# A change to a kernel

A Trainium2 kernel in Tile for eight cores. Each change is traced through the code before it is run; then its result is given, and at the end why.

## The inputs

From the reference program:

~~~python
kernel_name = 'mk_adaln_d1_jaxref_r4_b65933'
~~~

The reference program's inputs, by name, type and shape, before any split over the cores:

~~~text
L0_attn_x: bfloat16 [1, 2048, 512]
L0_attn_Wq: bfloat16 [512, 512]
L0_attn_Wk: bfloat16 [128, 512]
L0_attn_Wv: bfloat16 [128, 512]
L0_attn_Wo: bfloat16 [512, 512]
L0_ffn_router_w: bfloat16 [512, 64]
L0_ffn_router_bias: bfloat16 [64]
L0_ffn_wg: bfloat16 [64, 512, 128]
L0_ffn_wu: bfloat16 [64, 512, 128]
L0_ffn_wd: bfloat16 [64, 128, 512]
L0_ffn_swg: bfloat16 [2, 512, 512]
L0_ffn_swu: bfloat16 [2, 512, 512]
L0_ffn_swd: bfloat16 [2, 512, 512]
L0_c: bfloat16 [1, 512]
L0_wmod: bfloat16 [512, 3072]
~~~

## The kernel

This version passes the check below. Parts that the changes do not touch are left out, as marked.

~~~python
import contextlib
import numpy as np
import ml_dtypes
import concourse.bass as bass
import concourse.tile as tile
from concourse import mybir
BF = mybir.dt.bfloat16
F32 = mybir.dt.float32
F16 = mybir.dt.float16
I32 = mybir.dt.int32
ACT = mybir.ActivationFunctionType
OP = mybir.AluOpType
AX = mybir.AxisListType
NCORE = 8
NEG = -1.0e30
W = 16
X = 8
NX = 8 * X
XU = X
WX = 4
BIG = 1024.0
GROUPS = [list(range(8))]
def input_shard_spec():
    return {}
def _tables():
    bf = ml_dtypes.bfloat16
    p = np.arange(128)
    ident = np.eye(128, dtype=np.float32)
    upper = (p[:, None] < p[None, :]).astype(np.float32) + BIG * ident
    low = np.where(p[:, None] >= p[None, :] + 1, 0.0, NEG)
    diag = np.where(p[:, None] <= p[None, :], 0.0, NEG)
    delta = np.zeros((128, 4, 128), np.float32)
    for g in range(4):
        delta[p % 32 == g, g, :] = 1.0
    delta[p % 32 == 4] = 1.0
    rowadd = np.where(p % 32 == 4, NEG, 0.0)[:, None]
    j = p[None, :]
    mtri = np.concatenate([np.where(j <= p[:, None], 0.0, NEG), np.where(j > p[:, None], 0.0, NEG)], axis=1)
    shared = np.concatenate(
        [ident, upper, low, diag, delta.reshape(128, 512), np.ones((128, 32)), rowadd, mtri],
        axis=1,
    ).astype(bf)
    msink = np.full((8, 128, 2, 128), NEG, np.float32)
    ones = np.zeros((8, 128, 2, 128), np.float32)
    ones[:, p % 32 < 4] = 1.0
    for c in range(8):
        for qt in range(2):
            i = c * 256 + qt * 128 + p
            for s in range(4):
                v = s < i - 255
                for kv in range(4):
                    msink[c, 32 * kv + s, qt, v] = 0.0
    ones[0, p % 32 == 4, 1, :] = 1.0
    pw = np.zeros((8, 128, 8, X), np.float32)
    for c in range(8):
        pw[c, :, c, :] = 8.0 ** np.arange(X)
    keep = np.zeros((8, 128, 2), np.float32)
    keep[1:, :, 0] = 1.0
    keep[0, :, 1] = 1.0
    percore = np.concatenate(
        [msink.reshape(8, 128, 256), ones.reshape(8, 128, 256), keep, pw.reshape(8, 128, NX)],
        axis=2,
    ).astype(bf)
    iw = np.broadcast_to((BIG + np.arange(W))[:, None], (W, 64)).reshape(-1)
# ... lines 65 to 73 left out
def kernel(tc, ins, outs):
# ... lines 75 to 81 left out
    x = ins["L0_attn_x"]
    pid = nc.sync.partition_id()
    own = pid * 256
    mine = pid * 8
    halo = (pid * 256 + 1792) % 2048
    NT = (128 - W) // WX
    with (
        tc.sbuf_pool(name="cst", bufs=1) as cst,
        tc.sbuf_pool(name="wrk", bufs=1) as wrk,
# ... lines 91 to 93 left out
    ):
        att_scope = tc.sbuf_pool(name="att", bufs=1)
        att = att_scope.__enter__()
        def psA(name, dt=F32):
            n = 1024 if dt == F32 else 2048
            return ps.tile([128, n], dt, tag="A", bufs=2, name=name)
        def psB(name, dt=F32):
            n = 512 if dt == F32 else 1024
            return ps.tile([128, n], dt, tag="B", bufs=4, name=name)
        nc.scalar.preload_act_table_set("natural_log_exp_and_others")
        wkr = att.tile([128, 2, 512], BF, name="wkr")
        wqr = att.tile([128, 4, 512], BF, tag="wqr", name="wqr")
        wm = [att.tile([128, 4, 512], BF, name="wm%d" % j) for j in range(6)]
        wmd = ins["L0_wmod"][:, :].rearrange("(p k) n -> p k n", k=4)
        def load_wm(j):
            nc.sync.dma_start(out=wm[j][:], in_=wmd[:, :, j * 512 : (j + 1) * 512])
        xt = wrk.tile([128, 5, 512], BF, tag="xt", name="xt")
        nc.vector.memset(xt[0:32, 4, :], 0.0)
        cT = wrk.tile([128, 4], BF, name="cT")
        nc.scalar.dma_start(out=cT[:], in_=ins["L0_c"][0, :].rearrange("(p k) -> p k", k=4))
        csh = cst.tile([128, 1313], BF, name="csh")
        nc.scalar.dma_start(out=csh[:, 0:128], in_=d_shared[:, 0:128])
        nc.sync.dma_start(out=xt[:, 2:4, :], in_=x[0, bass.ds(own, 256), :].rearrange("(t p) d -> p t d", p=128))
        nc.sync.dma_start(out=xt[:, 0:2, :], in_=x[0, bass.ds(halo, 256), :].rearrange("(t p) d -> p t d", p=128))
        nc.scalar.dma_start(out=xt[0:4, 4, :], in_=x[0, 0:4, :])
        nc.scalar.dma_start(out=wkr[:, 0, :], in_=ins["L0_attn_Wk"][:, :])
        nc.scalar.dma_start(out=wkr[:, 1, :], in_=ins["L0_attn_Wv"][:, :])
        load_wm(0)
        load_wm(1)
        nc.sync.dma_start(out=wqr[:], in_=ins["L0_attn_Wq"][:, :].rearrange("(t p) c -> p t c", p=128))
        ident = csh[:, 0:128]
        upper = csh[:, 128:256]
# ... lines 126 to 130 left out
        cco = cst.tile([128, 514 + NX], BF, name="cco")
        nc.sync.dma_start(out=cco[:], in_=d_core[bass.ds(pid, 1), :, :].rearrange("o p n -> (o p) n"))
        nc.sync.dma_start(out=csh[:, 128:], in_=d_shared[:, 128:])
        msink = cco[:, 0:256].rearrange("p (t n) -> p t n", t=2)
        onesL = cco[:, 256:512].rearrange("p (t n) -> p t n", t=2)
        load_wm(2)
        load_wm(5)
        wor = att.tile([128, 4, 512], BF, name="wor")
        nc.sync.dma_start(out=wor[:], in_=ins["L0_attn_Wo"][:, :].rearrange("(t p) c -> p t c", p=128))
        load_wm(3)
        load_wm(4)
        wd = wrk.tile([128, 8, 512], BF, name="wd")
        nc.sync.dma_start(out=wd[:], in_=ins["L0_ffn_wd"][bass.ds(mine, 8), :, :].rearrange("e f d -> f e d"))
        rwb = wrk.tile([128, 4, 64], BF, name="rwb")
        nc.sync.dma_start(out=rwb[:], in_=ins["L0_ffn_router_w"][:, :].rearrange("(p k) e -> p k e", k=4))
        rbias = cst.tile([128, 64], BF, name="rbias")
        nc.sync.dma_start(out=rbias[:], in_=ins["L0_ffn_router_bias"][None, :].to_broadcast([128, 64]))
        chf = cst.tile([128, 1024 + NX * WX], F16, name="chf")
        nc.sync.dma_start(out=chf[:], in_=d_half[:, :])
        iota_w = chf[:, 0:1024]
        iota_x = chf[:, 1024:]
        ce = cst.tile([64, 64 + NX + NT + 1], F32, name="ce")
        nc.sync.dma_start(out=ce[:], in_=d_e64[:, :])
        blk = ce[:, 0:64]
        xc = ce[:, 64 : 64 + NX]
        thr = ce[:, 64 + NX : 64 + NX + NT]
        elc = ce[:, 64 + NX + NT :]
        swg = wrk.tile([128, 2, 4, 512], BF, tag="swg", name="swg")
        nc.sync.dma_start(out=swg[:], in_=ins["L0_ffn_swg"][:, :, :].rearrange("s (p k) h -> p s k h", k=4))
        swu = wrk.tile([128, 2, 4, 512], BF, tag="swu", name="swu")
        nc.sync.dma_start(out=swu[:], in_=ins["L0_ffn_swu"][:, :, :].rearrange("s (p k) h -> p s k h", k=4))
        wgu = wrk.tile([128, 8, 2, 512], BF, name="wgu")
        for t, wname in enumerate(("L0_ffn_wg", "L0_ffn_wu")):
            nc.sync.dma_start(
                out=wgu[:, :, t, :], in_=ins[wname][bass.ds(mine, 8), :, :].rearrange("e (p k) f -> p e (k f)", k=4)
            )
        swd = wrk.tile([128, 8, 512], BF, name="swd")
        nc.sync.dma_start(out=swd[:], in_=ins["L0_ffn_swd"][:, :, :].rearrange("s (j p) d -> p (s j) d", p=128))
        scopes.enter_context(
            tc.manual_schedule(
                engines={
                    mybir.EngineType.PE,
                    mybir.EngineType.Activation,
                    mybir.EngineType.DVE,
                    mybir.EngineType.Pool,
                }
            )
        )
        mx = [att.tile([128, 128], BF, name="mx%d" % q) for q in range(2)]
        for qt in range(2):
            nc.gpsimd.memset(mx[qt][:], 0.0)
        zero = cst.tile([128, 512], BF, name="zero")
        nc.vector.memset(zero[:], 0.0)
        warm = psA("warm")
        def fill(ap, n):
            for _ in range(n):
                nc.tensor.matmul(ap, lhsT=zero[:, 0:128], rhs=zero[:, 0 : ap.shape[-1]], start=True, stop=True)
        fill(warm[:, 0:512], 13)
        eps = cst.tile([128, 1], F32, name="eps")
        nc.vector.memset(eps[:], 1e-5)
        cf = wrk.tile([128, 4], F32, name="cf")
        nc.vector.tensor_copy(cf[:], cT[:])
        ex = wrk.tile([128, 4], F32, name="ex")
        nc.scalar.activation(ex[:], cf[:], ACT.Exp, scale=-1.0)
        nc.vector.tensor_scalar(out=ex[:], in0=ex[:], scalar1=1.0, scalar2=None, op0=OP.add)
        rc = wrk.tile([128, 4], F32, name="rc")
        nc.vector.reciprocal(rc[:], ex[:])
        sc = wrk.tile([128, 4], F32, name="sc")
        nc.vector.tensor_tensor(out=sc[:], in0=cf[:], in1=rc[:], op=OP.mult)
        shl = wrk.tile([128, 4, 2], BF, name="shl")
        nc.vector.tensor_copy(shl[:, :, 0], sc[:])
        nc.vector.tensor_tensor(out=shl[:, :, 1], in0=sc[:], in1=shl[:, :, 0], op=OP.subtract)
        def mod_mm(pm, n, j, strided):
            for ch in range(4):
                cols = slice(ch, 512, 4) if strided else slice(ch * 128, ch * 128 + 128)
                for k in range(4):
                    nc.tensor.matmul(
                        pm[:, 8 * n + 2 * ch : 8 * n + 2 * ch + 2],
                        lhsT=wm[j][:, k, cols],
                        rhs=shl[:, k, :],
                        start=(k == 0),
                        stop=(k == 3),
                    )
        def mod_sum(pm, n, name):
            r = wrk.tile([128, 4 * n], F32, name=name)
            nc.vector.tensor_reduce(
                out=r[:], in_=pm[:, 0 : 8 * n].rearrange("p (c t) -> p c t", t=2), axis=AX.X, op=OP.add
            )
            return r
        mv1 = wrk.tile([128, 5, 2], F32, name="mv1")
        rs1 = wrk.tile([128, 5], F32, name="rs1")
        xn = att.tile([128, 5, 512], BF, name="xn")
        def ln1_stats(t):
            st = rot.tile([128, 6], F32, name="st1", bufs=4)
            n = 32 if t == 4 else 128
            nc.vector.bn_stats(st[0:n], xt[0:n, t, :])
            nc.vector.bn_aggr(mv1[0:n, t, :], st[0:n])
        def ln1_rstd(a, b):
            lnv = rot.tile([128, 5], F32, name="lnv")
            n = 32 if a == 4 else 128
            nc.scalar.activation(lnv[0:n, a:b], mv1[0:n, a:b, 1], ACT.Ln, bias=eps[0:n])
            nc.scalar.activation(rs1[0:n, a:b], lnv[0:n, a:b], ACT.Exp, scale=-0.5)
        nb1 = wrk.tile([128, 5], F32, name="nb1")
        def ln1_norm_act(t):
            nc.vector.tensor_scalar(
                out=nb1[:, t : t + 1], in0=mv1[:, t, 0:1], scalar1=rs1[:, t : t + 1], scalar2=-1.0, op0=OP.mult, op1=OP.mult
            )
            nc.scalar.activation(xn[:, t, :], xt[:, t, :], ACT.Identity, scale=rs1[:, t : t + 1], bias=nb1[:, t : t + 1])
        def ln1_norm(t, eng):
            n = 32 if t == 4 else 128
            eng.tensor_scalar(
                out=xn[0:n, t, :], in0=xt[0:n, t, :], scalar1=mv1[0:n, t, 0:1], scalar2=rs1[0:n, t : t + 1],
                op0=OP.subtract, op1=OP.mult,
            )
        wqT = att.tile([128, 4, 512], BF, name="wqT")
        hT = att.tile([128, 4, 544], BF, name="hT")
        wkT = att.tile([128, 4, 2, 128], BF, name="wkT")
        def wk_transpose():
            pt = psA("pt_wk", BF)
            for hh in range(2):
                for c in range(4):
                    nc.tensor.transpose(pt[:, hh * 1024 + c * 128 : hh * 1024 + (c + 1) * 128], wkr[:, hh, c:512:4], ident)
            nc.scalar.activation(
                wkT[:].rearrange("p c h n -> p h c n"),
                pt[:].rearrange("p (h n) -> p h n", h=2)[:, :, 0:512].rearrange("p h (c n) -> p h c n", c=4),
                ACT.Copy,
            )
        ph = [psB("pt_h", BF) for c in range(4)]
        def h_transpose(t):
            n = 32 if t == 4 else 128
            for c in range(4):
                nc.tensor.transpose(ph[c][:, t * 128 : t * 128 + n], xn[0:n, t, c:512:4], ident[0:n, 0:n])
# ... lines 263 to 291 left out
        def wqT_copy(c):
            wo_ = wqT[:, c, :].rearrange("p (g v d) -> p g v d", g=4, v=4)
            wi_ = pwq[:, c * 512 : (c + 1) * 512].rearrange("p (v g d) -> p g v d", g=4, v=4)
            if c < 2:
                nc.scalar.activation(wo_, wi_, ACT.Copy)
            else:
                nc.vector.tensor_copy(wo_, wi_)
        ca = wrk.tile([128, 4], F32, name="ca")
        nc.vector.tensor_scalar(out=ca[:], in0=m1[:, 4:8], scalar1=1.0, scalar2=None, op0=OP.add)
        for c in range(4):
            if c % 2 == 0:
                nc.vector.tensor_scalar(
                    out=hT[:, c, :], in0=ph[c][:, 0:544], scalar1=ca[:, c : c + 1], scalar2=m1[:, c : c + 1], op0=OP.mult, op1=OP.add
                )
            else:
# ... lines 307 to 309 left out
        kT = att.tile([128, 544], BF, name="kT")
# ... lines 311 to 315 left out
        k0 = wrk.tile([128, 1], F32, name="k0")
        nc.vector.tensor_tensor(out=k0[:], in0=pk[:, 512:513], in1=cco[:, 513:514], op=OP.mult)
        nc.scalar.activation(kT[:, 256:512], pk[:, 256:512], ACT.Copy)
        keep = wrk.tile([128, 1], F32, name="keep")
        nc.gpsimd.tensor_copy(keep[:], cco[:, 512:513])
        for n0, n1 in ((0, 256), (512, 544)):
            nc.vector.tensor_scalar(out=kT[:, n0:n1], in0=pk[:, n0:n1], scalar1=keep[:], scalar2=k0[:], op0=OP.mult, op1=OP.add)
        qT = att.tile([128, 4, 256], BF, name="qT")
        for g2 in range(2):
# ... lines 325 to 340 left out
        V = att.tile([128, 5, 128], BF, name="V")
# ... lines 342 to 348 left out
        R = [att.tile([128, 512], BF, name="R%d" % q) for q in range(2)]
        pT = [att.tile([128, 3, 4, 512], BF, name="pT%d" % q) for q in range(2)]
        pTs = [att.tile([128, 512], BF, name="pTs%d" % q) for q in range(2)]
        x1 = wrk.tile([128, 2, 512], F32, name="x1")
        def max_unit(qt, u, fill=True):
# ... lines 354 to 356 left out
            def s_mm(c0, c1, k0, start, stop):
                for kk in range(2):
                    r = slice(32 * (2 * k2 + kk), 32 * (2 * k2 + kk) + 32)
                    nc.tensor.matmul(
                        pA[:, kk * 512 + c0 : kk * 512 + c1],
                        lhsT=qT[r, g, base : base + 128],
                        rhs=kT[r, k0 : k0 + c1 - c0],
                        start=start,
                        stop=stop,
                    )
# ... lines 367 to 384 left out
        def max_end(qt, k2):
            pt = psB("pt_m", BF)
            r = slice(64 * k2, 64 * k2 + 64)
            nc.tensor.transpose(pt[r, 0:128], mx[qt][:, r], ident)
            nc.vector.scalar_tensor_tensor(
                out=R[qt][r, :].rearrange("p (g q) -> p g q", g=4),
                in0=pt[r, None, 0:128].to_broadcast([64, 4, 128]),
                scalar=csh[r, 1056:1057],
                in1=delta[r, :].rearrange("p (g q) -> p g q", g=4),
                op0=OP.add,
                op1=OP.mult,
            )
        def exp_unit(qt, u, wide):
# ... lines 398 to 405 left out
            for kk in range(2):
                r = slice(32 * (2 * k2 + kk), 32 * (2 * k2 + kk) + 32)
                nc.tensor.matmul(os[kk], lhsT=kT[r, key : key + 128], rhs=qT[r, :, qt * 128 : (qt + 1) * 128], start=True, stop=False)
            for kk in range(2):
                r = slice(32 * (2 * k2 + kk), 32 * (2 * k2 + kk) + 32)
                nc.tensor.matmul(os[kk], lhsT=onesL[r, var, :], rhs=R[qt][r, :], start=False, stop=True)
            if wide:
# ... lines 413 to 423 left out
        def sink_unit(qt):
            pB = psB("pSs")
            for kv in range(4):
                r = slice(32 * kv, 32 * kv + 32)
                nc.tensor.matmul(
                    pB[r, :], lhsT=kT[r, 512:544], rhs=qT[r, :, qt * 128 : (qt + 1) * 128], start=True, stop=False
                )
            for kv in range(4):
                r = slice(32 * kv, 32 * kv + 32)
                nc.tensor.matmul(pB[r, :], lhsT=onesL[r, 0, 0:32], rhs=R[qt][r, :], start=False, stop=False)
            for kv in range(4):
                r = slice(32 * kv, 32 * kv + 32)
                nc.tensor.matmul(
                    pB[r, :], lhsT=ident[r, r], rhs=msink[r, qt, None, :].to_broadcast([32, 4, 128]), start=False, stop=True
                )
            nc.scalar.activation(pTs[qt][:], pB[:], ACT.Exp)
        YZ = {}
        def yz_alloc(qt):
            YZ[qt] = (psB("pY"), psB("pZ"))
        def yz_unit(qt, kb, first, last):
            pY, pZ = YZ[qt]
            for kv in range(4):
                r = slice(32 * kv, 32 * kv + 32)
                if kb < 3:
                    nc.tensor.matmul(pZ[r, :], lhsT=ones32, rhs=pT[qt][:, kb, kv, :], start=first, stop=last)
                else:
                    nc.tensor.matmul(pZ[r, :], lhsT=ones32[r, :], rhs=pTs[qt][r, :], start=first, stop=last)
            for kv in range(4):
                r = slice(32 * kv, 32 * kv + 32)
                if kb < 3:
                    nc.tensor.matmul(pY[r, :], lhsT=V[:, qt + kb, r], rhs=pT[qt][:, kb, kv, :], start=first, stop=last)
                else:
                    nc.tensor.matmul(pY[r, :], lhsT=V[r, 4, 0:32], rhs=pTs[qt][r, :], start=first, stop=last)
        def att_out(qt):
            pY, pZ = YZ[qt]
            lz = rot.tile([128, 512], F32, name="lz", bufs=1)
            nc.scalar.activation(lz[:], pZ[:], ACT.Ln)
            rec = rot.tile([128, 512], F32, name="rec", bufs=1)
            nc.scalar.activation(rec[:], lz[:], ACT.Exp, scale=-1.0)
            yT = rot.tile([128, 4, 128], BF, name="yT")
            nc.vector.tensor_tensor(out=yT[:].rearrange("p g q -> p (g q)"), in0=pY[:], in1=rec[:], op=OP.mult)
            return yT
        def wo_transpose(g):
            pt = psB("pt_wo", BF)
            for t in range(4):
                nc.tensor.transpose(pt[:, t * 128 : (t + 1) * 128], wop[:, t, g, :], ident)
            nc.scalar.activation(woT[:, g, :], pt[:, 0:512], ACT.Copy)
        def mod_part(pm, n, j, strided, chs):
            for ch in chs:
                cols = slice(ch, 512, 4) if strided else slice(ch * 128, ch * 128 + 128)
                for k in range(4):
                    nc.tensor.matmul(
                        pm[:, 8 * n + 2 * ch : 8 * n + 2 * ch + 2],
                        lhsT=wm[j][:, k, cols],
                        rhs=shl[:, k, :],
                        start=(k == 0),
                        stop=(k == 3),
                    )
# ... lines 482 to 487 left out
        sgn = wrk.tile([128, 4], F32, name="sgn")
        nc.gpsimd.tensor_scalar(out=sgn[:], in0=m2[:], scalar1=0.0, scalar2=-0.5, op0=OP.is_ge, op1=OP.add)
        ab = wrk.tile([128, 4], F32, name="ab")
        nc.gpsimd.tensor_tensor(out=ab[:], in0=m2[:], in1=sgn[:], op=OP.mult)
        nc.gpsimd.tensor_scalar(out=ab[:], in0=ab[:], scalar1=0.125, scalar2=4.0, op0=OP.max, op1=OP.mult)
        gab = wrk.tile([128, 4], F32, name="gab")
        nc.gpsimd.tensor_tensor(out=gab[:], in0=ab[:], in1=sgn[:], op=OP.mult)
        pv4 = psB("pv4")
        for c in range(4):
            for kv in range(4):
                r = slice(32 * kv, 32 * kv + 32)
                nc.tensor.matmul(pv4[r, 0:32], lhsT=hT[:, c, 512:544], rhs=wkT[:, c, 1, r], start=(c == 0), stop=(c == 3))
        nc.scalar.activation(V[:, 4, 0:32], pv4[:, 0:32], ACT.Copy)
        woT = wrk.tile([128, 4, 512], BF, tag="woT", name="woT")
        wop = att.tile([128, 4, 4, 128], BF, tag="wqr", name="wop")
# ... lines 503 to 509 left out
        elh = wrk.tile([64, 1], F16, name="elh")
        nc.gpsimd.tensor_copy(elh[:], elc)
        one64 = wrk.tile([64, 1], F16, name="one64")
        nc.gpsimd.memset(one64[:], 1.0)
        identf = cst.tile([128, 128], F32, name="identf")
        nc.gpsimd.tensor_copy(identf[:], ident)
        rwf = wrk.tile([128, 4, 64], F32, name="rwf")
# ... lines 517 to 520 left out
        def gb_mm(k):
            for i in range(2):
                nc.tensor.matmul(
                    pgb[:], lhsT=shl[:, k, i : i + 1].to_broadcast([128, 128]), rhs=wm[5][:, k, :],
                    start=(k == 0 and i == 0), stop=(k == 3 and i == 1),
                )
# ... lines 527 to 537 left out
        gb = wrk.tile([128, 512], F32, name="gb")
        gbs = rot.tile([128, 512], F32, tag="rec", bufs=1, name="gbs")
        nc.vector.tensor_scalar(out=gbs[:], in0=pgb[:], scalar1=0.0, scalar2=-0.5, op0=OP.is_ge, op1=OP.add)
        nc.vector.tensor_tensor(out=gb[:], in0=pgb[:], in1=gbs[:], op=OP.mult)
        exp_unit(0, 2, False)
# ... lines 543 to 558 left out
        cb_ = wrk.tile([128, 4], F32, name="cb_")
        nc.vector.tensor_scalar(out=cb_[:], in0=m3[:, 4:8], scalar1=1.0, scalar2=None, op0=OP.add)
        sbh = wrk.tile([128, 4, 2], BF, name="sbh")
        nc.vector.tensor_copy(sbh[:, :, 0], sb_)
        nc.vector.tensor_tensor(out=sbh[:, :, 1], in0=sb_, in1=sbh[:, :, 0], op=OP.subtract)
        rwm = wrk.tile([128, 4, 64], F32, name="rwm")
# ... lines 565 to 590 left out
        sbw = wrk.tile([128, 64], F32, name="sbw")
        nc.vector.tensor_copy(sbw[:], psbw[:, 0:64])
        def wd_scale(i):
            nc.vector.scalar_tensor_tensor(out=wd[:, i, :], in0=wd[:, i, :], scalar=4.0, in1=gb[:], op0=OP.mult, op1=OP.mult)
        mv2 = wrk.tile([128, 2, 2], F32, name="mv2")
        xn2 = wrk.tile([128, 2, 512], F32, tag="xn2", name="xn2")
        xn2b = wrk.tile([128, 2, 512], BF, name="xn2b")
        h2f = wrk.tile([128, 2, 512], F32, tag="h2f", name="h2f")
        h2b = wrk.tile([128, 4, 256], BF, name="h2b")
        lg = wrk.tile([128, 2, 64], F32, name="lg")
        t8 = wrk.tile([128, 2, 8], F32, name="t8")
        sel = wrk.tile([128, 2, 64], BF, name="sel")
        comb = wrk.tile([128, 2, 64], BF, name="comb")
        rk = wrk.tile([128, 2, 64], F16, name="rk")
        O = wrk.tile([128, 2, 1024], BF, tag="O", name="O")
        rkTb = wrk.tile([64, 2, 128], F32, name="rkTb")
        cnt = wrk.tile([64, 2], BF, name="cnt")
        cnta = wrk.tile([64, 8, 2], BF, name="cnta")
        def wo_x1(qt, yT):
            pO = psB("pO")
            for g in range(4):
                nc.tensor.matmul(pO[:], lhsT=yT[:, g, :], rhs=woT[:, g, :], start=(g == 0), stop=(g == 3))
            nc.vector.tensor_tensor(out=x1[:, qt, :], in0=pO[:], in1=xt[:, 2 + qt, :], op=OP.add)
        def ln2(h):
            st = rot.tile([128, 6], F32, name="st2")
            nc.vector.bn_stats(st[:], x1[:, h, :])
            nc.vector.bn_aggr(mv2[:, h, :], st[:])
            lnv = rot.tile([128, 1], F32, name="lnv2")
            nc.scalar.activation(lnv[:], mv2[:, h, 1:2], ACT.Ln, bias=eps[:])
            rs = rot.tile([128, 1], F32, name="rs2")
            nc.scalar.activation(rs[:], lnv[:], ACT.Exp, scale=-0.5)
            nc.vector.tensor_scalar(
                out=xn2[:, h, :], in0=x1[:, h, :], scalar1=mv2[:, h, 0:1], scalar2=rs[:], op0=OP.subtract, op1=OP.mult
            )
            (nc.gpsimd if h == 0 else nc.vector).tensor_copy(xn2b[:, h, :], xn2[:, h, :])
        def h2_transpose(h):
            pt = psB("pt_h2")
            for c in range(4):
                nc.tensor.transpose(pt[:, c * 128 : (c + 1) * 128], xn2[:, h, c:512:4], identf[:])
            nc.scalar.activation(h2f[:, h, 0:256], pt[:, 0:256], ACT.Copy)
            nc.vector.tensor_copy(h2f[:, h, 256:512], pt[:, 256:512])
            for c in range(4):
                nc.gpsimd.tensor_scalar(
                    out=h2b[:, c, h * 128 : (h + 1) * 128], in0=h2f[:, h, c * 128 : (c + 1) * 128],
                    scalar1=cb_[:, c : c + 1], scalar2=sb_[:, c : c + 1], op0=OP.mult, op1=OP.add,
                )
        nms = {}
        def router_a(h):
            pl = psB("pl")
            for c in range(4):
                nc.tensor.matmul(pl[:, 0:64], lhsT=h2f[:, h, c * 128 : (c + 1) * 128], rhs=rwm[:, c, :], start=(c == 0), stop=(c == 3))
            nc.vector.tensor_tensor(out=lg[:, h, :], in0=pl[:, 0:64], in1=sbw[:], op=OP.add)
            lb = rot.tile([128, 64], F32, name="lb")
            nc.vector.tensor_tensor(out=lb[:], in0=lg[:, h, :], in1=rbias[:], op=OP.add)
            nc.vector.max(t8[:, h, :], lb[:])
            nm = rot.tile([128, 1], F32, name="nm")
            nms[h] = nm
            nc.vector.tensor_scalar(out=sel[:, h, :], in0=lb[:], scalar1=t8[:, h, 3:4], scalar2=None, op0=OP.is_ge)
            nc.vector.tensor_reduce(out=nm[:], in_=lg[:, h, :], axis=AX.X, op=OP.max, negate=True)
# ... lines 650 to 663 left out
        def weights(h):
            nm = nms[h]
            ee = rot.tile([128, 64], F32, name="ee")
            nc.scalar.activation(ee[:], lg[:, h, :], ACT.Exp, bias=nm[:])
            ew = rot.tile([128, 64], F32, name="ew")
            ss = rot.tile([128, 1], F32, name="ss")
            nc.vector.scalar_tensor_tensor(
                out=ew[:], in0=ee[:], scalar=1.0, in1=sel[:, h, :], op0=OP.mult, op1=OP.mult, accum_out=ss[:]
            )
            rr = rot.tile([128, 1], F32, name="rr")
            nc.vector.reciprocal(rr[:], ss[:])
            nc.vector.tensor_scalar(out=comb[:, h, :], in0=ew[:], scalar1=rr[:], scalar2=None, op0=OP.mult)
# ... lines 676 to 695 left out
        XR = [moe.tile([128, 8, 2, 4, W * 4], BF, name="XR%d" % i) for i in range(2)]
        XRx = moe.tile([128, 8, 2, 4, WX * X], BF, name="XRx")
        XS = [moe.tile([128, 8, 2, 4, W * 4], BF, tag="XS%d" % i, name="XS%d" % i) for i in range(2)]
        XSx = moe.tile([128, 8, 2, 4, WX * X], BF, tag="XSx", name="XSx")
        YR = [moe.tile([128, 8, 512], BF, name="YR%d" % i) for i in range(2)]
        YRx = moe.tile([128, X // 2, 512], BF, name="YRx")
        out_scope = tc.collective(
            replica_groups=GROUPS, shared_outs=[XR[0][:], XR[1][:], XRx[:], cnta[:]], sems=6
        )
        cc = out_scope.__enter__()
        def xchg(slot, dst, src, **kw):
            inc = cc.remote_dma_broadcast_einops(dst, src, remote_sem=cc.sems[slot], **kw)
            cc.wait_inc(cc.sems[slot], inc, acquire=[dst])
        asT = wrk.tile([128, 8, 256], BF, name="asT")
        sh0 = [psA("psh0"), psA("psh1")]
        def shared0_mm(s, jj):
            for t, wt in enumerate((swg, swu)):
                for ch in range(4):
                    nc.tensor.matmul(
                        sh0[s][:, t * 512 + jj * 128 : t * 512 + (jj + 1) * 128], lhsT=wt[:, s, ch, jj * 128 : (jj + 1) * 128],
                        rhs=h2b[:, ch, 0:128], start=(ch == 0), stop=(ch == 3),
                    )
        def shared0_act(s):
            sg = rot.tile([128, 512], BF, name="sgs0", bufs=1)
            nc.scalar.activation(sg[:], sh0[s][:, 0:512], ACT.Silu)
            nc.vector.tensor_tensor(
                out=asT[:, 4 * s : 4 * s + 4, 0:128], in0=sh0[s][:, 512:1024].rearrange("p (j n) -> p j n", j=4),
                in1=sg[:].rearrange("p (j n) -> p j n", j=4), op=OP.mult,
            )
        def shared_up(h, j):
            s, jj = j // 4, j % 4
            t = slice(h * 128, h * 128 + 128)
            pg = psB("psh")
            for ch in range(4):
                nc.tensor.matmul(
                    pg[:, 0:128], lhsT=swg[:, s, ch, jj * 128 : (jj + 1) * 128], rhs=h2b[:, ch, t], start=(ch == 0), stop=(ch == 3)
                )
            for ch in range(4):
                nc.tensor.matmul(
                    pg[:, 128:256], lhsT=swu[:, s, ch, jj * 128 : (jj + 1) * 128], rhs=h2b[:, ch, t], start=(ch == 0), stop=(ch == 3)
                )
            sg = rot.tile([128, 128], BF, name="sgs", bufs=3)
            nc.scalar.activation(sg[:], pg[:, 0:128], ACT.Silu)
            nc.vector.tensor_tensor(out=asT[:, j, t], in0=pg[:, 128:256], in1=sg[:], op=OP.mult)
        def evac_mod(dst, src, ch, act):
            if act:
                nc.scalar.activation(dst, src, ACT.Identity, scale=cb_[:, ch : ch + 1], bias=sb_[:, ch : ch + 1])
            else:
                nc.vector.tensor_scalar(
                    out=dst, in0=src, scalar1=cb_[:, ch : ch + 1], scalar2=sb_[:, ch : ch + 1], op0=OP.mult, op1=OP.add
                )
        def dispatch(half, h):
            Ov = O[:, h, :].rearrange("p (w c e) -> p w c e", w=W, c=8)[:, :, :, 4 * half : 4 * half + 4]
            for ch in range(4):
                pd = psB("pd")
                nc.tensor.matmul(pd[:], lhsT=xn2b[:, h, ch:512:4], rhs=Ov, start=True, stop=True)
                evac_mod(
                    XS[half][:, :, h, ch, :].rearrange("p c (w e) -> p w c e", w=W),
                    pd[:].rearrange("p (w c e) -> p w c e", w=W, c=8),
                    ch,
                    ch < 3 if h == 0 else ch % 2 == 0,
                )
        def send(half, h):
            xchg(
                2 * h + half,
                XR[half][:, :, h].rearrange("p r c n -> p r (c n)"),
                XS[half][:, :, h].rearrange("p r c n -> p r (c n)"),
                rearrange="R p S f -> S p R f",
            )
# ... lines 765 to 773 left out
        send(0, 0)
        router_a(1)
        dispatch(1, 0)
        router_b(1)
        send(1, 0)
        xchg(4, cnta[:], cnt[:], repeat="R p f -> S p R f")
        weights(0)
        weights(1)
        nc.scalar.preload_act_table_set("silu_and_others")
        for jj in range(4):
            shared0_mm(1, jj)
        shared0_mm(0, 3)
        dispatch(0, 1)
        send(0, 1)
        dispatch(1, 1)
        send(1, 1)
        PT = moe.tile([128, 2, 8, 128], BF, name="PT")
        PTx = moe.tile([128, 2, X // 2, 128], BF, name="PTx")
        Ow = moe.tile([128, 2, 8, 128], BF, name="Ow")
        OwX = moe.tile([128, 2, X // 2, 128], BF, name="OwX")
        nc.gpsimd.memset(OwX[:], 0.0)
        def spread(h):
            nc.gpsimd.tensor_tensor(
                out=Ow[:, h, :, :].rearrange("p e (c w) -> p w c e", c=8),
                in0=O[:, h, :].rearrange("p (w c e) -> p w c e", w=W, c=8),
                in1=comb[:, h, None, :].to_broadcast([128, W, 64]).rearrange("p w (c e) -> p w c e", c=8),
                op=OP.mult,
            )
        spread(0)
        pc = psB("pt_c", BF)
        for h in range(2):
            nc.tensor.transpose(pc[0:64, h * 128 : (h + 1) * 128], comb[:, h, :], ident)
        shared_up(1, 0)
        mxc = wrk.tile([64, 1], F32, name="mxc")
        nc.vector.tensor_reduce(out=mxc[:], in_=cnta[:].rearrange("p r h -> p (r h)"), axis=AX.X, op=OP.max)
        gj = wrk.tile([64, NT], F32, name="gj")
        ge = wrk.tile([64, 1], F32, name="ge")
        nc.vector.tensor_scalar(out=gj[:], in0=thr, scalar1=mxc[:], scalar2=0.0, op0=OP.is_lt, op1=OP.add, accum_out=ge[:])
        combT = wrk.tile([64, 256], F16, name="combT")
        nc.vector.tensor_copy(combT[:], pc[0:64, 0:256])
        shared_up(1, 1)
        pX = psB("pX0")
        nc.tensor.matmul(pX[0:64, 0:1], lhsT=blk, rhs=ge[:], start=True, stop=True)
        x0 = wrk.tile([64, 3], F32, name="x0")
        nc.vector.tensor_copy(x0[:, 0:1], pX[0:64, 0:1])
        nc.vector.tensor_tensor(out=x0[:, 1:2], in0=x0[:, 0:1], in1=ge[:], op=OP.add)
        nc.vector.tensor_scalar(
            out=x0[:, 2:3], in0=x0[:, 0:1], scalar1=float(WX), scalar2=float(1 - W - BIG), op0=OP.mult, op1=OP.add
        )
        ovf = wrk.tile([64, 1], F16, name="ovf")
        nc.vector.tensor_scalar(out=ovf[:], in0=x0[:, 1:2], scalar1=float(XU), scalar2=None, op0=OP.is_gt)
        Sa = wrk.tile([64, NX], F32, name="Sa")
        nc.vector.tensor_scalar(out=Sa[:], in0=xc, scalar1=x0[:, 0:1], scalar2=None, op0=OP.is_ge)
        S = wrk.tile([64, NX], F16, name="S")
        nc.vector.scalar_tensor_tensor(out=S[:], in0=xc, scalar=x0[:, 1:2], in1=Sa[:], op0=OP.is_lt, op1=OP.mult)
        rkT = wrk.tile([64, 256], F16, name="rkT")
        nc.vector.tensor_scalar(out=rkT[:], in0=rkTb[:].rearrange("p h t -> p (h t)"), scalar1=x0[:, 2:3], scalar2=None, op0=OP.add)
        shared0_act(0)
        shared0_act(1)
        shared_up(1, 2)
        shared_up(1, 3)
        Ox = wrk.tile([128, 2, NX * WX], BF, name="Ox")
        R2 = wrk.tile([128, 2, NX], F16, name="R2")
        Wx = wrk.tile([128, 2, NX], BF, name="Wx")
        elw = wrk.tile([1, NX], F32, name="elw")
        elp = wrk.tile([1, 1], F32, name="elp")
        eli = wrk.tile([1, 1], I32, name="eli")
        pr2 = psB("pr2")
        for h in range(2):
            nc.tensor.matmul(pr2[:, h * NX : (h + 1) * NX], lhsT=rkT[:, h * 128 : (h + 1) * 128], rhs=S[:], start=True, stop=True)
        for h in range(2):
            nc.tensor.matmul(pr2[:, (2 + h) * NX : (3 + h) * NX], lhsT=combT[:, h * 128 : (h + 1) * 128], rhs=S[:], start=True, stop=True)
        nc.tensor.matmul(pr2[0:1, 4 * NX : 5 * NX], lhsT=elh[:], rhs=S[:], start=True, stop=True)
        nc.tensor.matmul(pr2[0:1, 5 * NX : 5 * NX + 1], lhsT=ovf[:], rhs=one64[:], start=True, stop=True)
        nc.vector.tensor_copy(R2[:].rearrange("p h n -> p (h n)"), pr2[:, 0 : 2 * NX])
        for h in range(2):
            nc.vector.tensor_tensor(
                out=Ox[:, h, :].rearrange("p (w n) -> p w n", w=WX),
                in0=R2[:, h, None, :].to_broadcast([128, WX, NX]),
                in1=iota_x.rearrange("p (w n) -> p w n", w=WX),
                op=OP.is_equal,
            )
        nc.vector.tensor_copy(Wx[:].rearrange("p h n -> p (h n)"), pr2[:, 2 * NX : 4 * NX])
        nc.vector.scalar_tensor_tensor(
            out=elw[:], in0=pr2[0:1, 4 * NX : 5 * NX], scalar=1.0, in1=cco[0:1, 514:], op0=OP.mult, op1=OP.mult, accum_out=elp[:]
        )
        nc.vector.tensor_copy(eli[:], elp[:])
        flg = wrk.tile([1, 1], I32, name="flg")
        nc.vector.tensor_copy(flg[:], pr2[0:1, 5 * NX : 5 * NX + 1])
        shared_up(1, 4)
        shared_up(1, 5)
        for h in range(2):
            for ch in range(4):
                pd = psB("pdx")
                nc.tensor.matmul(pd[:, 0 : NX * WX], lhsT=xn2b[:, h, ch:512:4], rhs=Ox[:, h, :], start=True, stop=True)
                evac_mod(
                    XSx[:, :, h, ch, :].rearrange("p c (w e) -> p w c e", w=WX),
                    pd[:, 0 : NX * WX].rearrange("p (w c e) -> p w c e", w=WX, c=8),
                    ch,
                    ch % 2 == 0,
                )
        xchg(5, XRx[:].rearrange("p r h c n -> p r (h c n)"), XSx[:].rearrange("p r h c n -> p r (h c n)"), rearrange="R p S f -> S p R f")
        for i in range(5, 8):
            wd_scale(i)
        spread(1)
        out_scope.__exit__(None, None, None)
        for h in range(2):
            for q in range(2):
                ov = OwX[:, h, :, :].rearrange("p x (q c t w) -> p q w c x t", q=2, c=8, t=2)[:, q, :, :, :, h]
                nc.gpsimd.tensor_tensor(
                    out=ov,
                    in0=Ox[:, h, :].rearrange("p (w c x q) -> p q w c x", w=WX, c=8, q=2)[:, q],
                    in1=Wx[:, h, None, :].to_broadcast([128, WX, NX]).rearrange("p w (c x q) -> p q w c x", c=8, q=2)[:, q],
                    op=OP.mult,
                )
        shared_up(1, 6)
        shared_up(1, 7)
        gw = [wrk.tile([128, 2, 1024], BF, tag=t, name="gw_" + t) for t in ("woT", "xn2", "h2f", "O")]
        gd = [wrk.tile([128, 5, 512], BF, tag="xt", name="gd0"), moe.tile([128, 4, 512], BF, tag="XSx", name="gd1")]
        wordv = nc.vector.value_load(eli[0:1, 0:1], min_val=0, max_val=8**X - 1)
        wordp = nc.gpsimd.value_load(eli[0:1, 0:1], min_val=0, max_val=8**X - 1)
        def granule_weights(xx):
            ev = (wordv >> (3 * xx)) & 7
            nc.vector.tensor_copy(gw[xx // 2][:, xx % 2, :], wgu[:, bass.ds(ev, 1), :, :].rearrange("p o t n -> p (o t n)"))
        for xx in range(X):
            ep = (wordp >> (3 * xx)) & 7
            nc.gpsimd.tensor_copy(gd[xx // 4][:, xx % 4, :], wd[:, bass.ds(ep, 1), :].rearrange("p o n -> p (o n)"))
        def pt_b(h):
            pt = psB("pt_o", BF)
            for e in range(8):
                nc.tensor.transpose(pt[:, e * 128 : (e + 1) * 128], Ow[:, h, e, :], ident)
            nc.scalar.activation(PT[:, h, :, :].rearrange("p e t -> p (e t)"), pt[:], ACT.Copy)
        def pt_c(h):
            ptx = psB("pt_ox", BF)
            for xx in range(X // 2):
                nc.tensor.transpose(ptx[:, xx * 128 : (xx + 1) * 128], OwX[:, h, xx, :], ident)
            nc.scalar.activation(PTx[:, h, :, :].rearrange("p e t -> p (e t)"), ptx[:, 0 : X // 2 * 128], ACT.Copy)
        fina = [
            wrk.tile([128, 8, 512], BF, tag="swg", name="fina0"),
            wrk.tile([128, 8, 512], BF, tag="swu", name="fina1"),
        ]
        cc = scopes.enter_context(
            tc.collective(
                replica_groups=GROUPS, shared_outs=[YR[0][:], YR[1][:], YRx[:], fina[0][:], fina[1][:]], sems=5
            )
        )
        YS = [moe.tile([128, 8, 512], BF, tag="XS%d" % i, name="YS%d" % i) for i in range(2)]
        YSx = moe.tile([64, 2, X // 2, 512], BF, name="YSx")
        acts = {}
        def expert_up(u):
            if u < 8:
                half, e4, e = u // 4, u % 4, u
                xv = XR[half][:].rearrange("p r h c (w e) -> p c e (r h) w", e=4)
                pg = psB("pge")
                for ch in range(4):
                    nc.tensor.matmul(pg[:, 0:256], lhsT=wgu[:, e, 0, ch * 128 : (ch + 1) * 128], rhs=xv[:, ch, e4], start=(ch == 0), stop=(ch == 3))
                for ch in range(4):
                    nc.tensor.matmul(pg[:, 256:512], lhsT=wgu[:, e, 1, ch * 128 : (ch + 1) * 128], rhs=xv[:, ch, e4], start=(ch == 0), stop=(ch == 3))
                sg = rot.tile([128, 256], BF, name="sge", bufs=3)
                nc.scalar.activation(sg[:], pg[:, 0:256], ACT.Silu)
                ae = rot.tile([128, 2, 8 * W], BF, name="ae", bufs=3)
                nc.vector.tensor_tensor(
                    out=ae[:].rearrange("p h (r w) -> p r h w", r=8),
                    in0=pg[:, 256:512].rearrange("p (r h w) -> p r h w", r=8, h=2),
                    in1=sg[:].rearrange("p (r h w) -> p r h w", r=8, h=2),
                    op=OP.mult,
                )
                acts[u] = (ae, None)
            else:
                pg = psB("pgx")
                n = 16 * WX
                for q in range(2):
                    xx = 2 * (u - 8) + q
                    xv = XRx[:].rearrange("p r h c (w e) -> p c e (r h) w", e=X)
                    for t in range(2):
                        o = pg[:, (2 * t + q) * n : (2 * t + q + 1) * n]
                        for ch in range(4):
                            c0 = t * 512 + ch * 128
                            nc.tensor.matmul(o, lhsT=gw[xx // 2][:, xx % 2, c0 : c0 + 128], rhs=xv[:, ch, xx], start=(ch == 0), stop=(ch == 3))
                sg = rot.tile([128, 2 * n], BF, name="sgx", bufs=3)
                nc.scalar.activation(sg[:], pg[:, 0 : 2 * n], ACT.Silu)
                ax = rot.tile([128, 2 * n], BF, name="ax", bufs=3)
                nc.vector.tensor_tensor(out=ax[:], in0=pg[:, 2 * n : 4 * n], in1=sg[:], op=OP.mult)
                acts[u] = (ax, None)
        def expert_down(u):
            a, ev = acts.pop(u)
            py = psA("py")
            if u < 8:
                half, e4 = u // 4, u % 4
                for h in range(2):
                    nc.tensor.matmul(py[:, h * 512 : (h + 1) * 512], lhsT=a[:, h, :], rhs=wd[:, u, :], start=True, stop=True)
                nc.scalar.activation(YS[half][:, e4, :], py[:, 0:512], ACT.Copy)
                nc.vector.tensor_copy(YS[half][:, 4 + e4, :], py[:, 512:1024])
            else:
                n = 16 * WX
                for q in range(2):
                    nc.tensor.matmul(
                        py[0:n, q * 512 : (q + 1) * 512], lhsT=a[:, q * n : (q + 1) * n], rhs=gd[(2 * (u - 8) + q) // 4][:, (2 * (u - 8) + q) % 4, :], start=True, stop=True
                    )
                nc.scalar.activation(YSx[:, 0, u - 8, :], py[0:n, 0:512], ACT.Copy)
                nc.vector.tensor_copy(YSx[:, 1, u - 8, :], py[0:n, 512:1024])
        xs = wrk.tile([128, 2, 512], F32, name="xs")
        def shared_down(h):
            pO = psB("pshd")
            for j in range(8):
                nc.tensor.matmul(pO[:], lhsT=asT[:, j, h * 128 : (h + 1) * 128], rhs=swd[:, j, :], start=(j == 0), stop=(j == 7))
            tmp = rot.tile([128, 512], F32, name="shtmp", bufs=1)
            nc.vector.scalar_tensor_tensor(out=tmp[:], in0=pO[:], scalar=4.0, in1=gb[:], op0=OP.mult, op1=OP.mult)
            nc.vector.tensor_tensor(out=xs[:, h, :], in0=tmp[:], in1=x1[:, h, :], op=OP.add)
        back = "R (S w) x d -> S (R w) x d"
        NU = 8 + X // 2
        expert_up(0)
        expert_up(1)
        for u in range(NU):
# ... lines 988 to 996 left out
            if u == 4:
                pt_b(1)
            if u == 5:
                pt_c(0)
            if u == 6:
                pt_c(1)
            if u == 3:
                xchg(0, YR[0][:], YS[0][:], rearrange=back)
            if u == 7:
                xchg(1, YR[1][:], YS[1][:], rearrange=back)
        for q in range(2):
            xchg(2, YRx[64 * q : 64 * q + 64], YSx[:, q], rearrange=back)
        flag = nc.values_load(flg[0:1, 0:1], min_val=0, max_val=64)
        fw = moe.tile([128, 4096], BF, tag="XR0", name="fw")
        fF = moe.tile([128, 2, 1024], F32, tag="XR1", name="fF")
        left = wrk.tile([64, 256], BF, name="left")
        fcl = wrk.tile([128, 2, 64], F32, name="fcl")
        with tc.If(flag > 0):
            nc.vector.scalar_tensor_tensor(
                out=left[:], in0=rkTb[:].rearrange("p h t -> p (h t)"), scalar=BIG + W - 0.5, in1=combT[:], op0=OP.is_ge, op1=OP.mult
            )
            nc.vector.scalar_tensor_tensor(
                out=left[:], in0=rkT[:], scalar=XU * WX + 0.5, in1=left[:], op0=OP.is_ge, op1=OP.mult
            )
            pl_ = psB("pt_left", BF)
            for h in range(2):
                nc.tensor.transpose(pl_[:, h * 64 : (h + 1) * 64], left[:, h * 128 : (h + 1) * 128], ident[0:64, 0:64])
            nc.vector.tensor_copy(fcl[:].rearrange("p h e -> p (h e)"), pl_[:, 0:128])
            nc.vector.memset(fF[:, :, 0:512], 0.0)
            with tc.For_i(0, 64, 1) as ie:
                fg = fw[:, 0:512].rearrange("p (k f) -> p k f", k=4)
                fu = fw[:, 512:1024].rearrange("p (k f) -> p k f", k=4)
                fd = fw[:, 1024:1536]
                nc.sync.dma_start(out=fg, in_=ins["L0_ffn_wg"][bass.ds(ie, 1), :, :].rearrange("e (p k) f -> p (e k) f", k=4))
                nc.sync.dma_start(out=fu, in_=ins["L0_ffn_wu"][bass.ds(ie, 1), :, :].rearrange("e (p k) f -> p (e k) f", k=4))
                nc.sync.dma_start(out=fd, in_=ins["L0_ffn_wd"][bass.ds(ie, 1), :, :].rearrange("e f d -> f (e d)"))
                pg = psB("pgf")
                for t, wt in enumerate((fg, fu)):
                    for ch in range(4):
                        nc.tensor.matmul(
                            pg[:, t * 256 : (t + 1) * 256], lhsT=wt[:, ch, :], rhs=h2b[:, ch, :], start=(ch == 0), stop=(ch == 3)
                        )
                sg = rot.tile([128, 256], BF, name="sge", bufs=3)
                nc.scalar.activation(sg[:], pg[:, 0:256], ACT.Silu)
                af = rot.tile([128, 2, 8 * W], BF, name="ae", bufs=3)
                nc.vector.tensor_tensor(out=af[:].rearrange("p h n -> p (h n)"), in0=pg[:, 256:512], in1=sg[:], op=OP.mult)
                for h in range(2):
                    pyf = psB("pyf")
                    nc.tensor.matmul(pyf[:], lhsT=af[:, h, :], rhs=fd, start=True, stop=True)
                    nc.vector.scalar_tensor_tensor(
                        out=fF[:, h, 0:512], in0=pyf[:], scalar=fcl[:, h, bass.ds(ie, 1)], in1=fF[:, h, 0:512], op0=OP.mult, op1=OP.add
                    )
            for h in range(2):
                nc.vector.scalar_tensor_tensor(out=fF[:, h, 0:512], in0=fF[:, h, 0:512], scalar=4.0, in1=gb[:], op0=OP.mult, op1=OP.mult)
                nc.vector.tensor_tensor(out=xs[:, h, :], in0=xs[:, h, :], in1=fF[:, h, 0:512], op=OP.add)
        fin = wrk.tile([128, 2, 512], BF, name="fin")
        for h in range(2):
            pf = psB("pf%d" % h)
            for e in range(8):
                nc.tensor.matmul(pf[:], lhsT=PT[:, h, e, :], rhs=YR[e // 4][:, h * 4 + e % 4, :], start=(e == 0), stop=False)
            for xx in range(X // 2):
                nc.tensor.matmul(pf[:], lhsT=PTx[:, h, xx, :], rhs=YRx[:, xx, :], start=False, stop=(xx == X // 2 - 1))
            nc.vector.tensor_tensor(out=fin[:, h, :], in0=pf[:], in1=xs[:, h, :], op=OP.add)
            xchg(3 + h, fina[h][:], fin[:, h, :], repeat="R p f -> S p R f")
            ov = out[0, :, :].rearrange("(r t p) d -> t p r d", r=8, p=128)[h]
            nc.sync.dma_start(out=ov, in_=fina[h][:])
~~~

## The check

Each version is built for the chip and then run in the instruction-level simulator with its race detector on. The run must end, and the outputs must be finite and agree with the reference within bounds. A version can fail by a data race, a semaphore race, a deadlock, NaN or inf, wrong values, a read of memory that it has not written, or a refusal by the build. The simulator fills memory that was never written with NaN and refuses most reads of bytes that still belong to an earlier tile. Tile gives a tile its slot at its first write; tiles of one tag take their slots in the order in which the code first writes them, while other ready work may be reordered; a deadlock over slots is found when the kernel is built. The race detector takes semaphore waits and drains, with what follows from them, as order. Queue order serves between TensorE's matmuls and transposes, except in the row-tile case below; on another engine it does not order a compute instruction's write after an earlier compute instruction's read, whatever the distance. It also counts as data races, when nothing orders them, two engines on one PSUM bank and 32-partition quadrant, reads included; two matmuls from different row tiles of one tiling mode into one bank and quadrant; and two Pool instructions in which different Q7 cores both read or both write the same 16 partitions, the cores being counted from each operand's start partition. A wait on an engine's compute instruction covers its earlier compute instructions. Most reads of SBUF or PSUM bytes last written under another tensor's name are refused, padding included.

## Change 1, to the kernel above

~~~diff
--- before.py
+++ after.py
@@ -4,6 +4,7 @@
 import concourse.bass as bass
 import concourse.tile as tile
 from concourse import mybir
+from concourse.libnrt import PhysicalAddress, get_dma_mask_from_physical, logical_to_physical_core_id
 BF = mybir.dt.bfloat16
 F32 = mybir.dt.float32
 F16 = mybir.dt.float16
@@ -828,10 +829,7 @@
         nc.vector.scalar_tensor_tensor(out=S[:], in0=xc, scalar=x0[:, 1:2], in1=Sa[:], op0=OP.is_lt, op1=OP.mult)
         rkT = wrk.tile([64, 256], F16, name="rkT")
         nc.vector.tensor_scalar(out=rkT[:], in0=rkTb[:].rearrange("p h t -> p (h t)"), scalar1=x0[:, 2:3], scalar2=None, op0=OP.add)
-        shared0_act(0)
-        shared0_act(1)
         shared_up(1, 2)
-        shared_up(1, 3)
         Ox = wrk.tile([128, 2, NX * WX], BF, name="Ox")
         R2 = wrk.tile([128, 2, NX], F16, name="R2")
         Wx = wrk.tile([128, 2, NX], BF, name="Wx")
@@ -860,8 +858,9 @@
         nc.vector.tensor_copy(eli[:], elp[:])
         flg = wrk.tile([1, 1], I32, name="flg")
         nc.vector.tensor_copy(flg[:], pr2[0:1, 5 * NX : 5 * NX + 1])
-        shared_up(1, 4)
-        shared_up(1, 5)
+        shared0_act(0)
+        shared0_act(1)
+        shared_up(1, 3)
         for h in range(2):
             for ch in range(4):
                 pd = psB("pdx")
@@ -886,8 +885,8 @@
                     in1=Wx[:, h, None, :].to_broadcast([128, WX, NX]).rearrange("p w (c x q) -> p q w c x", c=8, q=2)[:, q],
                     op=OP.mult,
                 )
-        shared_up(1, 6)
-        shared_up(1, 7)
+        for j in range(4, 8):
+            shared_up(1, j)
         gw = [wrk.tile([128, 2, 1024], BF, tag=t, name="gw_" + t) for t in ("woT", "xn2", "h2f", "O")]
         gd = [wrk.tile([128, 5, 512], BF, tag="xt", name="gd0"), moe.tile([128, 4, 512], BF, tag="XSx", name="gd1")]
         wordv = nc.vector.value_load(eli[0:1, 0:1], min_val=0, max_val=8**X - 1)
@@ -909,12 +908,12 @@
                 nc.tensor.transpose(ptx[:, xx * 128 : (xx + 1) * 128], OwX[:, h, xx, :], ident)
             nc.scalar.activation(PTx[:, h, :, :].rearrange("p e t -> p (e t)"), ptx[:, 0 : X // 2 * 128], ACT.Copy)
         fina = [
-            wrk.tile([128, 8, 512], BF, tag="swg", name="fina0"),
-            wrk.tile([128, 8, 512], BF, tag="swu", name="fina1"),
+            wrk.tile([128, 2, 8, 256], BF, tag="swg", name="fina0"),
+            wrk.tile([128, 2, 8, 256], BF, tag="swu", name="fina1"),
         ]
         cc = scopes.enter_context(
             tc.collective(
-                replica_groups=GROUPS, shared_outs=[YR[0][:], YR[1][:], YRx[:], fina[0][:], fina[1][:]], sems=5
+                replica_groups=GROUPS, shared_outs=[YR[0][:], YR[1][:], YRx[:], fina[0][:], fina[1][:]], sems=7
             )
         )
         YS = [moe.tile([128, 8, 512], BF, tag="XS%d" % i, name="YS%d" % i) for i in range(2)]
@@ -1051,12 +1050,31 @@
                 nc.vector.tensor_tensor(out=xs[:, h, :], in0=xs[:, h, :], in1=fF[:, h, 0:512], op=OP.add)
         fin = wrk.tile([128, 2, 512], BF, name="fin")
         for h in range(2):
-            pf = psB("pf%d" % h)
-            for e in range(8):
-                nc.tensor.matmul(pf[:], lhsT=PT[:, h, e, :], rhs=YR[e // 4][:, h * 4 + e % 4, :], start=(e == 0), stop=False)
-            for xx in range(X // 2):
-                nc.tensor.matmul(pf[:], lhsT=PTx[:, h, xx, :], rhs=YRx[:, xx, :], start=False, stop=(xx == X // 2 - 1))
-            nc.vector.tensor_tensor(out=fin[:, h, :], in0=pf[:], in1=xs[:, h, :], op=OP.add)
-            xchg(3 + h, fina[h][:], fin[:, h, :], repeat="R p f -> S p R f")
-            ov = out[0, :, :].rearrange("(r t p) d -> t p r d", r=8, p=128)[h]
-            nc.sync.dma_start(out=ov, in_=fina[h][:])
+            for c in range(2):
+                d = slice(c * 256, (c + 1) * 256)
+                pf = psB("pf")
+                for e in range(8):
+                    nc.tensor.matmul(pf[:, 0:256], lhsT=PT[:, h, e, :], rhs=YR[e // 4][:, h * 4 + e % 4, d], start=(e == 0), stop=False)
+                for xx in range(X // 2):
+                    nc.tensor.matmul(pf[:, 0:256], lhsT=PTx[:, h, xx, :], rhs=YRx[:, xx, d], start=False, stop=(xx == X // 2 - 1))
+                nc.vector.tensor_tensor(out=fin[:, h, d], in0=pf[:, 0:256], in1=xs[:, h, d], op=OP.add)
+        for arm in tc.SwitchCoreId([mybir.EngineType.Pool]):
+            rank = arm.logical % 8
+            first = arm.logical - rank
+            phys = [logical_to_physical_core_id(first + r, arm.node_id_4, trn_type="TRN2") for r in range(8)]
+            root = PhysicalAddress.from_phys(phys[0])
+            masks = [get_dma_mask_from_physical(p, phys[0]) for p in phys]
+            for h in range(2):
+                for c in range(2):
+                    slot = cc.sems[3 + 2 * h + c]
+                    cc.remote_dma(
+                        fina[h][:, c, rank, :], fin[:, h, c * 256 : (c + 1) * 256], remote_sem=slot,
+                        pid=root.pnc, routing_id=root.rid, dma_engine_mask=masks[rank],
+                    )
+                    if rank == 0:
+                        cc.wait_inc(slot, sum(bin(m).count("1") for m in masks), acquire=[fina[h][:, c]])
+        with tc.If(pid == 0):
+          for h in range(2):
+            for c in range(2):
+                ov = out[0, :, c * 256 : (c + 1) * 256].rearrange("(r t p) d -> t p r d", r=8, p=128)[h]
+                nc.sync.dma_start(out=ov, in_=fina[h][:, c])
~~~

### Trace

1. Hunks in order.
- Import of `PhysicalAddress`, `get_dma_mask_from_physical`, `logical_to_physical_core_id`.
- `shared0_act(0)`, `shared0_act(1)`, `shared_up(1, 3)` move from before the `pr2` block to after the `flg` copy. PSUM tags A and B, `sgs0`, `sgs`, `asT`.
- `shared_up(1, 4)` and `(1, 5)` move from before `pdx` to after the `OwX` products, joined with 6 and 7.
- `fina` becomes `[128, 2, 8, 256]` under tags `swg`, `swu`; `sems` goes from 5 to 7.
- The tail computes two column halves per `h` in `pf[:, 0:256]`. The broadcast becomes a `remote_dma` to rank 0, with slots 3 to 6, inside a per-core switch on Pool. `out` is stored under `tc.If(pid == 0)`.

2. Tag A: can the later `shared0_act` starve a slot? `sh0` holds both A slots. The next printed A tile after the move is `py` in `expert_down`, and `shared0_act(1)` still precedes it. Each call reads `sh0[s][:, 0:512]` on ACT and `512:1024` on DVE, and Tile orders those reads. `sgs0` has `bufs=1`: the second `Silu` waits for the first DVE product, which comes earlier in DVE order. No cycle forms.

3. Tag B, four slots, first writes in order from `pt_c`: `pt_c`, `psh`(1,0), `psh`(1,1), `pX0`, `psh`(1,2), `pr2`, `psh`(1,3), then eight `pdx`, then `psh`(1,4).
- `psh`(1,2) has a slot once the product of (1,0) is done, which is earlier on DVE.
- `pr2` has one once the `combT` copy out of `pc` is done, also earlier.
- The third `pdx` waits for the `flg` copy, the last reader of `pr2`; it precedes.
- `psh`(1,4) waits for an `evac_mod`, earlier on ACT or DVE.
Every release comes from an instruction earlier in the text, and the manual order keeps that text order on PE, ACT, DVE and Pool. No deadlock.

4. `asT`: are columns 128 to 255 complete before `shared_down(1)`? All eight `shared_up(1, j)` stand before the unit loop; (1,3) writes `asT[:, 3, 128:256]`, 4 to 7 the rest. `shared_down` is defined after them, and its calls are in lines left out inside the loop. Tile tracks the read after write.

5. ACT tables: `silu_and_others` is preloaded earlier. The moved calls use `Silu`; the neighbours use `Identity` and `Copy`. The Trainium skill's ScalarE page puts cheap functions such as copy and identity into every set, so nothing switches in between.

6. `fina` bytes: 2*8*256 = 4096 elements, the same as 8*512, so no space changes. Do remote writes meet old reads of `swg` or `swu`? The last readers are `shared_up(1, 4..7)`, textually before the `fina` list and before the second collective names `fina` in `shared_outs`. That collective's entry covers the readers on every core as it did for the broadcast, with the readers still ahead of it.

7. Tail arithmetic. For h=0, c=0: `d` = 0:256; eight matmuls read `YR[e // 4][:, e % 4, 0:256]`, with start only at e=0, and four read `YRx[:, xx, 0:256]`, with stop at xx=3. Output is 1024 bytes of one 2 KiB bank. The first clears the bank's bits; no other group is open in that tile. For h=1, c=1: `YR[...][:, 4 + e % 4, 256:512]`. Four `pf` tiles fill four slots in turn, and each is read by one DVE add into its `fin` quarter. Values equal the old sum.

8. Slots: 3+2h+c gives 3, 4, 5, 6; with `sems=7`, indices 0 to 6 exist. Slots 0 to 2 belong to the `xchg` calls. No slot is shared between quarters, so increments for one quarter cannot satisfy another's wait.

9. Semaphore value: can rank 0 pass early? All eight ranks send to the same `slot` on the root, with masks `masks[rank]`. The wait is the sum of the bit counts of all eight masks. The Trainium skill's DMA page says each participating engine's last descriptor is a strongly ordered +1. If a masked `remote_dma` posts one per mask engine, only all data landed reaches the sum; a partial count stays below it. How this helper counts is not printed; the formula agrees with that mechanism.

10. Can rank 0 hang? Its arm sends (0,0), then waits. Other arms send all four quarters without waiting on the root. Their `fin` comes from PE and DVE work that depends only on earlier exchanges. Rank 0's own send precedes its wait. No cycle.

11. Writes on the root: source `fin[:, h, c*256:...]` is `[128, 256]`; destination `fina[h][:, c, rank, :]` is `[128, 256]`. Eight ranks hit disjoint `rank` rows, so no two writes overlap. Pool sends only after DVE's `fin` write by Tile's tracking. `fin` is not rewritten.

12. The store: does SP read before the wait? `acquire=[fina[h][:, c]]` is recorded in rank 0's arm; the store is traced later and reads the same bytes, so it follows the switch. `tc.If(pid == 0)` takes the register value made by `nc.sync.partition_id()`, and its body is SP DMAs only. The view: 2048 = 8*2*128; `[h]` gives p, r, d = 128, 8, 256, matching `fina[h][:, c]`. Four stores cover t=0,1 and both column halves: all of `out` on core 0.

13. Cores 1 to 7: is their `out` left unwritten? Yes; nothing else printed stores it. They also never read `fina`, so no unwritten read occurs in the kernel. Failure would need the comparison to take `out` from another core. No printed line settles which cores' copies are compared; this remains the largest doubt, with NaN as its symptom.

14. Weighing. The reordering keeps every slot release ahead, the halves sum the same terms, and each slot gets one full count. The riskiest new access is the root's store of `fina`; `cc.wait_inc(slot, sum(...), acquire=[fina[h][:, c]])` closes it. Residual doubts are the outputs of cores 1 to 7 and the helper's mask accounting. No certain fault was found, so the forecast is a pass with moderate confidence.

Verdict before the run: it passes the check (chance of passing: 62 in 100).

### Result

The version passed the check.

## Why change 1 passed

A near version read memory that it had not written, or went out of bounds:

~~~text
concourse.bass_interp.WorkerFailure: Worker process crashed during simulation: 2 (exit code 1), 3 (exit code 1), 4 (exit code 1), 5 (exit code 1), 6 (exit code 1), 7 (exit code 1), 8 (exit code 1)
Worker 2 raised RuntimeError: Attempt to read data for sbuf tensor fina0_1503 (id: 167) accessed memory that's potentially conflicting with
- swg_153 (line 159, id: 24)
(The other workers' errors are in this exception's `raised`, and on stderr.)
~~~

From that version to this one:

~~~diff
--- before.py
+++ after.py
@@ -1074,5 +1074,6 @@
                     if rank == 0:
                         cc.wait_inc(slot, sum(bin(m).count("1") for m in masks), acquire=[fina[h][:, c]])
-        for h in range(2):
+        with tc.If(pid == 0):
+          for h in range(2):
             for c in range(2):
                 ov = out[0, :, c * 256 : (c + 1) * 256].rearrange("(r t p) d -> t p r d", r=8, p=128)[h]
~~~

The riskiest place is the final store. The sends write `fina` only on rank 0: all eight cores target `pid=root.pnc`, and no other printed line writes it on cores 1 to 7. There `fina[0]` is a name over the `swg` slot, still holding the weights loaded into `swg`. `with tc.If(pid == 0)` keeps the store, the only reader of `fina`, off those cores.

The near version differs only by that line. Its stores ran on every core, and seven of eight workers, 2 to 8, failed; worker 2's error names `fina0_1503` against `swg_153`. The missing worker 1 is likely core 0. The message decides the rule here: a store's read of SBUF bytes that still belong to an earlier tile is refused.

On core 0 the bytes arrive in time because `acquire=[fina[h][:, c]]` names what the store reads. `wait_inc` itself executes nothing; a reader after the switch's join waits for the largest total announced in any arm, here rank 0's, which adds the sum of the eight masks' bit counts. Slots 3 to 6 of `sems=7` are separate, so no quarter fills another's count. What a chip would do is not run.

The trace in hindsight. The forecast was right. Step 13 decided it: cores 1 to 7 "never read `fina`", true because of the `tc.If(pid == 0)` that step 12 cites, though the last step names only `wait_inc`.

Step 10 is false where it says of rank 0: "Its arm sends (0,0), then waits." Here `wait_inc` holds no engine, so rank 0 issues all four sends, and the later stores wait.

Step 4 rested on left-out calls of `shared_down`, step 6 on a guess about collective entry, and step 9 on a conditional about the helper's count. The pass settles, for the simulator, that `out` from core 0 alone is accepted and that the mask sum is met.

To carry over. To carry over: when a broadcast becomes a send to one root, and nothing else writes the receive buffer on the other cores, check that every reader of it runs only on the root, since elsewhere the buffer's slot still holds an earlier tile, as here, or was never written.
